# Two-layer transformer with squared-score attention, rotary attention and mixture-of-experts routing

A Trainium2 kernel in Tile, and a series of changes to it. Each change is traced through the code, then its result is given.

The kernel runs a two-layer network over eight sequences of 256 tokens, held as four groups of 512 rows. `attention0` does the first layer's attention; `second_half` then interleaves the first layer's networks for groups 1 to 3, rotary attention, top-two routing and the expert networks, with fixed pieces placed by step number through `at` and other pieces drawn from `queue`. PE does the matmuls and transposes into PSUM banks that `bank` hands out in rotation, and DVE and ACT evacuate them. Routed rows pass through the DRAM tiles `slots` and `answers` by DMA. Tile derives the waits from tile accesses and slot counts, and `tc.manual_schedule` holds PE to code order.

## The inputs

The reference program's inputs, by name, type and shape:

~~~text
L0_attn_hidden_states: float32 [8, 256, 128]
L0_attn_Wq: float32 [256, 128]
L0_attn_Wk: float32 [256, 128]
L0_attn_Wv: float32 [1024, 128]
L0_attn_Wo: float32 [128, 1024]
L0_attn_g_weight: float32 [64]
L0_ffn_gate_w: float32 [2, 128]
L0_ffn_w1: float32 [2, 128, 512]
L0_ffn_b1: float32 [2, 512]
L0_ffn_w2: float32 [2, 512, 128]
L0_ffn_b2: float32 [2, 128]
L0_ffn_sw1: float32 [128, 512]
L0_ffn_sb1: float32 [512]
L0_ffn_sw2: float32 [512, 128]
L0_ffn_sb2: float32 [128]
L1_attn_W_qkv: float32 [128, 384]
L1_attn_W_o: float32 [128, 128]
L1_ffn_Wg: float32 [8, 128]
L1_ffn_W1: float32 [8, 256, 128]
L1_ffn_W2: float32 [8, 256, 128]
L1_ffn_W3: float32 [8, 128, 256]
~~~

## The kernel

This version passes the check below. Parts that the changes do not touch are left out, as marked.

~~~python
import math
from contextlib import ExitStack
import numpy as np
import concourse.bass as bass
import concourse.tile as tile
from concourse import mybir
from concourse.masks import make_identity
from concourse._compat import with_exitstack
F32 = mybir.dt.float32
BF16 = mybir.dt.bfloat16
I32 = mybir.dt.int32
AF = mybir.ActivationFunctionType
ALU = mybir.AluOpType
AX = mybir.AxisListType
P = 128
B, T, D = 8, 256, 128
NT = B * T // P
TG = 4
NG = NT // TG
GW = TG * P
NH = 16
FD = 16
HD = 64
DH = 8
HID = 512
E, F = 8, 256
NFC = E * F // P
SN = 2 * TG + E - 1
SW = D + 2
SC = 3 * P
NEG = -1e30
LN_EPS = 1e-5
RMS_EPS = 1e-5
HEADS = [8 * f + 2 * i + j for f in range(2) for j in range(2) for i in range(4)]
S_GW, S_WG, S_B1, S_G = 0, 2, 10, 22
C_COS, C_SIN, C_M2, C_M4, C_TRI, C_TWO, C_SEL, C_ONE, C_LOW, C_FULL, C_TILE, C_DEST, C_END = 0, 256, 512, 514, 518, 582, 614, 742, 746, 748, 752, 767, 775
def shape_constants():
    half = DH // 2
    freqs = np.arange(half, dtype=np.float32) / np.float32(half)
    theta = np.float32(1.0) / np.float32(10000.0) ** freqs
    ang = np.arange(T, dtype=np.float32)[:, None] * theta[None, :]
    p = np.arange(P)
    c = np.zeros((P, C_END), np.float32)
    c[:, C_COS : C_COS + T] = np.cos(ang)[:, p % half].T
    sign = np.where(p % DH < half, -1.0, 1.0).astype(np.float32)
    c[:, C_SIN : C_SIN + T] = np.sin(ang)[:, p % half].T * sign[:, None]
    for j in range(2):
        c[:, C_M2 + j] = (p // FD) % 2 == j
    for j in range(4):
        c[:, C_M4 + j] = (p // DH) % 4 == (j + 1) % 4
        c[:, C_ONE + j] = p % 32 == 3 * j
    c[:, C_LOW] = p % 32 < DH
    c[:, C_LOW + 1] = p % 32 >= DH
    e = np.arange(E)
    c[:, C_TRI : C_TRI + E * E] = (e[None, :] < e[:, None]).reshape(1, -1)
    for j in range(2):
        c[j * HD : (j + 1) * HD, C_TWO + j] = 1.0
        c[p % 32 == j, C_SEL + j * HD : C_SEL + (j + 1) * HD] = 1.0
    c[:, C_FULL : C_FULL + TG] = P * np.arange(TG)
    c[:, C_TILE : C_TILE + SN] = np.arange(SN)
    tr = np.arange(2 * TG)
    c[:, C_DEST : C_DEST + 2 * TG] = 2 * ((tr // 2)[None, :] * P + p[:, None]) + tr % 2
    return c
# ... lines 64 to 83 left out
):
    nc = tc.nc
    early = ExitStack()
    dram = ctx.enter_context(tc.tile_pool(name="dram", bufs=1, space=bass.MemoryType.DRAM))
    cpool = ctx.enter_context(tc.tile_pool(name="const", bufs=1))
    xpool = ctx.enter_context(tc.tile_pool(name="x", bufs=6))
    gpool = ctx.enter_context(tc.tile_pool(name="group", bufs=2))
    hpool = ctx.enter_context(tc.tile_pool(name="hidden", bufs=4))
    spool = ctx.enter_context(tc.tile_pool(name="stat", bufs=4))
    first = ExitStack()
    w0pool = first.enter_context(tc.tile_pool(name="first", bufs=1, side="right"))
    layer0 = ExitStack()
    wpool = layer0.enter_context(tc.tile_pool(name="work", bufs=3))
    lpool = layer0.enter_context(tc.tile_pool(name="layer0", bufs=2))
    ps_a = early.enter_context(tc.tile_pool(name="ps_a", bufs=2, space=bass.MemoryType.PSUM))
    ps_m = early.enter_context(tc.tile_pool(name="ps_m", bufs=2, space=bass.MemoryType.PSUM))
    def m_bank(name):
        return ps_m.tile([P, 512], F32, tag="m", name=name)
    turns = [m_bank, m_bank]
    def bank(name):
        f = turns.pop(0)
        turns.append(f)
        return f(name)
    def load(src, cols, name, eng, pool=cpool):
        t = pool.tile([src.shape[0], cols], F32, tag=name, name=name, bufs=1)
        eng.dma_start(t, src)
        return t
    def load_x(g):
        t = xpool.tile([P, TG, D], F32, tag="x", name=f"x0_{g}")
        nc.sync.dma_start(
            t, x[g * GW : (g + 1) * GW, :].rearrange("(t p) d -> p t d", p=P)
        )
        return t
    def load_xt(g):
        t = lpool.tile([P, GW], F32, tag="xt", name=f"xt_{g}", bufs=NG)
        nc.sync.dma_start(t, xt[:, g * GW : (g + 1) * GW])
        return t
    xts = {0: load_xt(0)}
# ... lines 122 to 125 left out
    wo_raw = hpool.tile([P, 8 * D], F32, tag="hid", name="wo_raw")
    nc.scalar.dma_start(wo_raw, wo)
    xs = {0: load_x(0)}
    for g in range(1, NG):
        xts[g] = load_xt(g)
        xs[g] = load_x(g)
    w1_sb = load(w1, 3 * HID, "w1", nc.sync, w0pool)
    w2_sb = load(w2, 3 * HID, "w2", nc.sync, w0pool)
    b2_sb = load(b2, D, "b2", nc.gpsimd)
    wqkv_sb = load(wqkv, 3 * D, "wqkv", nc.gpsimd)
    wsw_sb = load(wsw, 2 * D, "wsw", nc.gpsimd)
    wo1_sb = load(wo1, D, "wo1", nc.gpsimd)
    ident = cpool.tile([P, P], F32, tag="ident", name="ident")
    make_identity(nc, ident)
    ident_bf = cpool.tile([P, P], BF16, tag="ident_bf", name="ident_bf")
    nc.vector.tensor_copy(ident_bf, ident)
    def blocks(name, inside, outside, lower):
        t = wpool.tile([P, SC], F32, tag="at", name=name)
# ... lines 144 to 155 left out
    causal = lpool.tile([P, 2 * P], F32, tag="causal", name="causal", bufs=1)
# ... lines 157 to 160 left out
    mask = cpool.tile([P, 4 * P], BF16, tag="mask", name="mask")
    for j in range(4):
        nc.vector.tensor_copy(mask[:, j * P : (j + 1) * P], neg[:, 0:P])
    before = cpool.tile([P, P], BF16, tag="before", name="before")
# ... lines 165 to 174 left out
    ones_bf = cpool.tile([P, P], BF16, tag="ones_bf", name="ones_bf")
    nc.gpsimd.memset(ones_bf, 1.0)
    slots = [
        dram.tile([SN * P, SW], F32, tag=f"slots{g}", name=f"slots{g}") for g in range(NG)
    ]
    answers = [
        dram.tile([2 * GW, D], F32, tag=f"answers{g}", name=f"answers{g}") for g in range(NG)
    ]
    empty = cpool.tile([P, SW], F32, tag="empty", name="empty")
    nc.gpsimd.memset(empty, 0.0)
    nc.gpsimd.memset(empty[:, D + 1 : D + 2], 1e6)
    for t in slots:
        nc.sync.dma_start(
            t.rearrange("(t p) w -> p t w", p=P),
            empty.unsqueeze(1).broadcast_to([P, SN, SW]),
        )
    def column(name, value):
        t = cpool.tile([P, 1], F32, tag=name, name=name)
        nc.gpsimd.memset(t, value)
        return t
# ... lines 195 to 197 left out
    wo_sb = lpool.tile([P, 8, D], F32, tag="wo", name="wo_sb", bufs=1)
    nc.vector.tensor_scalar_mul(
        wo_sb.rearrange("p c d -> p (c d)"), wo_raw, sml[:, S_G : S_G + 1]
    )
    ones3 = cpool.tile([3, 1], F32, tag="ones3", name="ones3")
    nc.gpsimd.memset(ones3, 1.0)
    b2col = cpool.tile([P, 1], F32, tag="b2col", name="b2col")
    gcol = cpool.tile([P, 1], F32, tag="gcol", name="gcol")
    gdiff = cpool.tile([P, P], F32, tag="gdiff", name="gdiff")
    def network_constants():
        pb = bank("pb")
        nc.tensor.matmul(pb[:, 0:1], b2_sb, ones3, start=True, stop=True)
        nc.vector.tensor_copy(b2col, pb[:, 0:1])
        nc.vector.tensor_sub(gcol, sml[:, S_GW : S_GW + 1], sml[:, S_GW + 1 : S_GW + 2])
        nc.vector.tensor_copy(gdiff, gcol.broadcast_to([P, P]))
    def transposed(src, name, eng, pbank=None, dst=None):
        pt = (pbank or bank)(f"pt_{name}")
        for t in range(TG):
            nc.tensor.transpose(pt[:, t * P : (t + 1) * P], src[:, t, :], ident)
        if dst is None:
            dst = gpool.tile([P, GW], F32, tag="xT", name=f"xT_{name}")
        if eng is nc.scalar:
            nc.scalar.copy(dst, pt)
        else:
            nc.vector.tensor_copy(dst, pt)
        return dst
    def layernorm(r, name, y=None):
        return scaled_rows(r, name, spreads(r, name), y)
    def spreads(r, name):
        n = r.shape[1]
        mv = spool.tile([P, n, 2], F32, tag="mv", name=f"mv_{name}")
        for t in range(n):
            st = spool.tile([P, 6], F32, tag="bn", name=f"bn_{name}_{t}")
            nc.vector.bn_stats(st, r[:, t, :])
            nc.vector.bn_aggr(mv[:, t, :], st)
        sd = spool.tile([P, n], F32, tag="sd", name=f"sd_{name}")
        nc.scalar.activation(sd, mv[:, :, 1], AF.Sqrt, bias=eps_ln)
        rs = spool.tile([P, n], F32, tag="rs", name=f"rs_{name}")
        nc.vector.reciprocal(rs, sd)
        return mv, rs
    def scaled_rows(r, name, spread, y=None):
        mv, rs = spread
        n = r.shape[1]
        if y is None:
            y = xpool.tile([P, n, D], F32, tag="x", name=f"x_{name}")
        for t in range(n):
            nc.vector.tensor_scalar(
                y[:, t, :],
                r[:, t, :],
                mv[:, t, 0:1],
                rs[:, t : t + 1],
                ALU.subtract,
                ALU.mult,
            )
        return y
    SQ_SCALE = 0.25 * math.sqrt(0.5)
    def attention0():
        two = cst[:, C_TWO : C_TWO + 32]
        sel = cst[:, C_SEL : C_SEL + P]
        xsum = spool.tile([P, B], F32, tag="xsum", name="xsum", bufs=1)
        vsum = spool.tile([P, 8, B], F32, tag="vsum", name="vsum", bufs=1)
        rsT = [
            lpool.tile([P, 512], F32, tag=f"rsT{i}", name=f"rsT{i}", bufs=1) for i in range(2)
# ... lines 261 to 264 left out
        def project(g):
            xT = xts[g]
            qTs[g] = lpool.tile([P, 2, GW], F32, tag="qT", name=f"qT_{g}")
            kTs[g] = gpool.tile([P, 4, GW], F32, tag="kT", name=f"kT_{g}")
            vs[g] = [
                hpool.tile([P, 2, NH * HD], F32, tag="hid", name=f"v_{g}_{s}") for s in range(2)
            ]
            def queries(f):
                pq = bank(f"pq_{g}_{f}")
                nc.tensor.matmul(
                    pq, wqk_sb[:, f * P : (f + 1) * P], xT, start=True, stop=True
                )
                nc.scalar.copy(qTs[g][:, f, :], pq)
            def keys(f):
                pk = bank(f"pk_{g}_{f}")
                nc.tensor.matmul(
                    pk, wqk_sb[:, (2 + f) * P : (3 + f) * P], xT, start=True, stop=True
                )
                for j in range(2):
                    nc.vector.tensor_scalar_mul(
                        kTs[g][:, 2 * f + j, :], pk, cst[:, C_M2 + j : C_M2 + j + 1]
                    )
            def values(t, hf):
                pv = bank(f"pv_{g}_{t}_{hf}")
                w = slice(hf * 512, (hf + 1) * 512)
                nc.tensor.matmul(
                    pv, xT[:, t * P : (t + 1) * P], wv_sb[:, w], start=True, stop=True
                )
                nc.scalar.copy(vs[g][t // 2][:, t % 2, w], pv)
            out = []
            for hf in range(2):
                out += [(queries, hf), (keys, hf), (values, 0, hf), (values, 1, hf)]
            out += [(values, t, hf) for hf in range(2) for t in (2, 3)]
            return out
        def sums():
# ... lines 300 to 318 left out
        def scores(n):
# ... lines 320 to 322 left out
            ps = ps_q.tile([P, 4, 512], F32, tag="q", name=f"s_{n}")
            rows = [slice(32 * i, 32 * i + 32) for i in range(4)]
            for i, r in enumerate(rows):
                nc.tensor.matmul(
# ... lines 327 to 340 left out
            at = wpool.tile([P, 4, SC], F32, tag="at", name=f"at_{n}")
            nc.scalar.activation(at, ps[:, :, 0:SC], AF.Square, bias=rt_half, scale=SQ_SCALE)
            nc.vector.scalar_tensor_tensor(
                at[:, :, 0 : 2 * P],
# ... lines 345 to 351 left out
        def attend0(n):
            b, s = n // 4, n % 4
            at, v = ats.pop(n), vs[b // 2][b % 2]
            py = ps_a.tile([P, 2, 2, P], F32, tag="a", name=f"py_{n}")
            for cc in range(2):
                for part in range(2):
                    for hh in range(2):
# ... lines 359 to 369 left out
                        else:
                            nc.tensor.matmul(
                                py[o, cc, 1],
                                v[:, 1, w],
                                at[:, i, P : 2 * P],
                                start=False,
                                stop=True,
                            )
            y = lpool.tile([P, 2, 2, P], F32, tag="y", name=f"y_{n}", bufs=11)
# ... lines 379 to 384 left out
            y2 = lpool.tile([P, 512], F32, tag="y2", name=f"y2_{n}", bufs=4)
# ... lines 386 to 388 left out
        def norms(b):
# ... lines 390 to 394 left out
            st = lpool.tile([P, 512], F32, tag="st", name=f"st_{b}", bufs=1)
            nc.vector.transpose(st, pm)
            sd = spool.tile([P, 16, 2], F32, tag="sdr", name=f"sdr_{b}")
# ... lines 398 to 406 left out
            rs = lpool.tile([P, 512], F32, tag="rs", name=f"rs_{b}", bufs=1)
            nc.vector.transpose(rs, rt)
            rs0[b] = rs
        def spread(b):
            rows = dram.tile([2, 4, 512], F32, tag="norms", name=f"nr_{b}", bufs=2)
            t = lpool.tile([P, 4, 512], F32, tag="bc", name=f"bc_{b}")
            for j in range(2):
                nc.sync.dma_start(rows[j], rs0[b][j:P:32, :])
            for j in range(2):
                nc.sync.dma_start(
                    t[j * HD : (j + 1) * HD], rows[j : j + 1].broadcast_to([HD, 4, 512])
                )
            for s in range(4):
                rs0[b, s] = t[:, s, :]
        def scaled(b, s):
            if b == B - 1:
                pb = bank(f"pbc_{b}{s}")
                r = slice(32 * s, 32 * s + 32)
                nc.tensor.matmul(pb, sel[r, :], rs0[b][r, :], start=True, stop=True)
            else:
                pb = rs0[b, s]
            yn = ys.pop(4 * b + s)
            nc.vector.tensor_mul(yn, yn, pb)
            ys[b, s] = yn.rearrange("p (c t) -> p c t", c=2)
        def outputs(b, q):
# ... lines 432 to 443 left out
            if t == 0:
                rs0["r", g] = gpool.tile([P, TG, D], F32, tag="r", name=f"r0_{g}")
# ... lines 446 to 449 left out
        def drain():
            t = [hpool.tile([P, 4, GW], F32, tag="hid", name=f"f0_{i}") for i in range(2)]
            at = {"x0T": t[0][:, 0, :], "x1T": t[0][:, 1, :]}
            ring = [t[0][:, 2, :], t[0][:, 3, :], t[1][:, 0, :], t[1][:, 1, :]]
            used, ps = {"hq": 0, "ps": 0}, []
            def buf(name, _):
                if name in at:
                    return at[name]
                used["hq"] += 1
                return ring[used["hq"] % 4]
            def pbank(_):
                if not ps:
                    ps.append(ps_q.tile([P, 4, 512], F32, tag="q", name="pf0"))
                used["ps"] += 1
                return ps[0][:, used["ps"] % 3, :]
# ... lines 465 to 509 left out
    def ffn0(g, buf, pbank, obank, even):
        got, hq = {}, {}
        def turn():
            got["x"] = transposed(xs[g], f"f{g}", nc.scalar)
        def split():
            pd = bank(f"pd_{g}")
            nc.tensor.matmul(pd, gdiff, got["x"], start=True, stop=True)
            got[0] = buf("x0T", g)
            nc.vector.scalar_tensor_tensor(
                got[0], pd, 0.0, got["x"], ALU.is_ge, ALU.mult
            )
            got[1] = buf("x1T", g)
            nc.gpsimd.tensor_sub(got[1], got["x"], got[0])
        def up(n):
            k = (8 + n) % 12
            ph = pbank(f"ph_{g}_{n}")
            nc.tensor.matmul(
                ph,
                w1_sb[:, k * P : (k + 1) * P],
                got[("x", 0, 1)[n // 4]],
                start=True,
                stop=True,
            )
            h = hq[n] = buf("hq", f"{g}_{n}")
            bias = sml[:, S_B1 + k : S_B1 + k + 1]
            if even(n):
                nc.scalar.activation(h, ph, AF.Relu, bias=bias)
            else:
                nc.vector.tensor_scalar(h, ph, bias, 0.0, ALU.add, ALU.max)
        def down(n):
            k = (8 + n) % 12
            if n == 0:
                got["o"] = obank(f"pf_{g}")
            nc.tensor.matmul(
                got["o"],
                w2_sb[:, k * P : (k + 1) * P],
                hq.pop(n),
                start=(n == 0),
                stop=(n == 11),
            )
        def back():
            got["y"] = buf("hq", f"{g}_y")
            nc.scalar.activation(got["y"], got["o"], AF.Identity, bias=b2col)
        def ended():
            pt = pbank(f"pb_{g}")
            for t in range(TG):
                w = slice(t * P, (t + 1) * P)
                nc.tensor.transpose(pt[:, w], got["y"][:, w], ident)
            r = got["r"] = gpool.tile([P, TG, D], F32, tag="r", name=f"r1_{g}")
            nc.vector.tensor_add(r, pt.rearrange("p (t d) -> p t d", t=TG), xs[g])
            got["s"] = spreads(r, f"f{g}")
        def normed():
            xs[g] = scaled_rows(got["r"], f"f{g}", got["s"])
        out = [(turn,), (split,), (up, 0), (up, 1)]
        for n in range(2, 12):
            out += [(up, n), (down, n - 2)]
        return out + [(down, 10), (down, 11), (back,), (ended,), (normed,)]
    def in_line(lists):
        out = lists[0][:4]
        for i, pieces in enumerate(lists):
            body, ends = pieces[4:-2], pieces[-2:]
            if i + 1 < len(lists):
                after = lists[i + 1]
                body = body[:-4] + after[0:1] + body[-4:] + after[1:3]
                ends = ends[:1] + after[3:4] + ends[1:]
            out += body + ends
        return out
    def mid(name, g):
        return midpool.tile(
            [P, GW], F32, tag=name, name=f"{name}_{g}", bufs=3 if name == "hq" else 1
        )
    def o_bank(name):
        return ps_o.tile([P, 512], F32, tag="o", name=name)
    def a_bank(name):
        return ps_a.tile([P, 2, T], F32, tag="a", name=name).rearrange("p a t -> p (a t)")
    def q_bank(name):
        return ps_q.tile([P, 2, 512], F32, tag="q", name=name)[:, 0, :]
    def mid_done():
        nonlocal mpool
        mid_pools.close()
        first.close()
        mpool = ctx.enter_context(tc.tile_pool(name="layer2", bufs=2, side="right", reuse_waits="tile"))
        turns.append(o_bank)
    slot, later = [0], None
    def second_half():
        fixed, queue = {}, []
        def at(s, *piece):
            fixed.setdefault(s, []).append(piece)
        nonlocal later
        later = at
        qms, prs, aug, ysb, yTs, pas, state, rs = {}, {}, {}, {}, {}, {}, {}, {}
        low, high = cst[:, C_LOW : C_LOW + 1], cst[:, C_LOW + 1 : C_LOW + 2]
        maxima = [
            lpool.tile([P, 2, P], F32, tag=f"mx{i}", name=f"mx{i}", bufs=1) for i in range(2)
# ... lines 604 to 607 left out
        for i in range(2):
            t = lpool.tile([P, TG, NH, 32], F32, tag=f"vaug{i}", name=f"vaug{i}", bufs=1)
            nc.gpsimd.memset(t, 1.0)
            vaug.append(t)
        rows = [slice(32 * i, 32 * i + 32) for i in range(4)]
        def pairs(name):
            return [
                ps_q.tile([P, 2, 512], F32, tag="q", name=f"{name}_{h}") for h in range(2)
            ]
        def inputs(g):
            rot = {}
            def turn():
                rot["x"] = transposed(xs[g], f"b{g}", nc.scalar)
                qT = lpool.tile([P, 2, GW], F32, tag="rq", name=f"rq_{g}")
                kT = gpool.tile([P, 4, GW], F32, tag="kT", name=f"kr_{g}")
                state[g] = qT, kT, vaug[g % 2]
            def rotated(n, part):
# ... lines 625 to 629 left out
                t = lpool.tile([P, 2, T], F32, tag="part", name=f"part_{g}_{n}{part}")
# ... lines 631 to 639 left out
                if part == 1:
                    full = lpool.tile([P, GW], F32, tag="rk", name=f"rk_{g}_{n}", bufs=1)
# ... lines 642 to 645 left out
            def masked(n):
# ... lines 647 to 650 left out
                else:
                    for j in range(4):
# ... lines 653 to 658 left out
                        )
            def values():
                pv = bank(f"pw_{g}")
                for t in range(TG):
# ... lines 663 to 673 left out
            s = 12 * g - 12
            at(s, turn)
            for n in range(2):
                at(s + 1 + 2 * n, rotated, 1 - n, 0)
                at(s + 1 + 2 * n, rotated, 1 - n, 1)
                at(s + 2 + 2 * n, masked, 1 - n)
            at(s + 6, values)
        def largest(b, part):
            qT, kT, _ = state[b // 2]
            c = (b % 2) * T
            ps = pairs(f"sa_{b}{part}")
            js = slice(0, 4) if part == 0 else slice(2 * part - 2, 2 * part)
            n_low = (3, 2, 1)[part]
            q = slice(c, c + P) if part == 0 else slice(c + P, c + T)
            k = slice(c, c + P) if part == 0 else slice(c, c + T)
            for i, r in enumerate(rows):
                o = ps[i // 2][:, i % 2, :]
                nc.tensor.matmul(
                    o.rearrange("p (j k) -> p j k", j=js.stop - js.start)[:, :n_low, :],
                    qT[r, 0, q],
                    kT[r, js.start : js.start + n_low, k],
                    start=True,
                    stop=False,
                )
            for i, r in enumerate(rows):
                if part == 1:
                    break
                o = ps[i // 2][:, i % 2, :]
                nc.tensor.matmul(
                    o.rearrange("p (j k) -> p j k", j=js.stop - js.start)[:, n_low, :],
                    qT[r, 1, q],
                    kT[r, 3, k],
                    start=False,
                    stop=False,
                )
            for i in range(4):
                o = ps[i // 2][:, i % 2, :]
                if part == 0:
                    nc.tensor.matmul(o, ident_bf, mask, start=False, stop=True)
                else:
                    nc.tensor.matmul(
                        o.rearrange("p (j k) -> p j k", j=2)[:, :, P : 2 * P],
                        ident_bf,
                        mask[:, 0 : 2 * P].rearrange("p (j k) -> p j k", j=2),
                        start=False,
                        stop=True,
                    )
            mx = maxima[b % 2][:, min(part, 1), :].rearrange("p (i r) -> p i r", r=32)
            for h in range(2):
                nc.vector.tensor_reduce(
                    mx[:, 2 * h : 2 * h + 2, 3 * js.start : 3 * js.stop - 2 : 3],
                    ps[h].rearrange("p i (j k) -> p i j k", j=js.stop - js.start),
                    AX.X,
                    ALU.max,
                    negate=True,
                )
        def turn_maxima(b):
# ... lines 731 to 734 left out
            qms[b] = lpool.tile([P, 2, T], F32, tag="qm", name=f"qm_{b}")
# ... lines 736 to 744 left out
        def weights(b, part):
# ... lines 746 to 748 left out
            n = 2 if part < 2 else 4
            k = slice(c, c + P) if part < 2 else slice(c + P, c + T)
            q = slice(0, T) if part < 2 else slice(P, T)
            wd = T if part < 2 else P
            for jj in range(n):
# ... lines 754 to 762 left out
            pr = hpool.tile([P, 4, 512], F32, tag="hid", name=f"pr_{b}{part}")
# ... lines 764 to 778 left out
        def attend1(b, j):
            va = state[b // 2][2]
            t, jp, jj = 2 * (b % 2), j // 2, j % 2
            if jj == 0:
                pas[b] = ps_a.tile([P, 2, T], F32, tag="a", name=f"pa_{b}{jp}")
# ... lines 784 to 795 left out
            if j == 0:
                ysb[b] = lpool.tile([P, 4, T], F32, tag="ya", name=f"ya_{b}", bufs=1)
            if jj == 1:
                nc.scalar.copy(ysb[b][:, 2 * jp : 2 * jp + 2, :], pa)
        def turned(b, q):
# ... lines 801 to 806 left out
            den = spool.tile([P, NH, 1], F32, tag="den", name=f"den_{b}{q}")
            nc.vector.reciprocal(den, heads[:, :, DH : DH + 1])
            if q == 0:
                aug[b] = lpool.tile([P, 2, D], F32, tag="y1", name=f"y1_{b}")
# ... lines 811 to 815 left out
        def back1(b):
            y = aug.pop(b)
            pt = bank(f"pyu_{b}")
            for q in range(2):
                nc.tensor.transpose(pt[:, q * P : (q + 1) * P], y[:, q, :], ident)
            yTs[b] = lpool.tile([P, T], F32, tag="y1T", name=f"y1T_{b}")
            nc.scalar.copy(yTs[b], pt[:, :T])
        def ended1(b):
# ... lines 824 to 834 left out
            if s == 0:
                rs[g] = gpool.tile([P, TG, D], F32, tag="r", name=f"r2_{g}")
# ... lines 837 to 839 left out
                xs[g][:, 2 * s : 2 * s + 2, :],
            )
            if s == 1:
                at(6 * (b + 2) + 4, normed1, g, spreads(rs[g], f"b{g}"))
        def normed1(g, spread):
            pay = [
                route.tile([P, TG, SW], F32, tag=f"pay{r}", name=f"pay{g}{r}") for r in range(2)
            ]
            xs[g] = scaled_rows(rs[g], f"b{g}", spread, pay[0][:, :, 0:D])
            nc.scalar.copy(pay[1][:, :, 0:D], xs[g])
            routed(g, pay, 12 * g + 22)
        nets, slot_is = {}, {}
        def routed(g, pay, s):
            turn, scores, chances, count, places = gates(g, xs[g], pay)
            def placed():
                slot_is[g], nets[g] = places()
            late = g == NG - 1
            for i, piece in zip((1, 2, 3, 4, 5) if late else (2, 3, 4, 5, 7), (turn, scores, count, placed, chances)):
                at(s + i, piece)
            for t in range(TG):
                at(s + (6 + t // 2 if late else 8 + t), sent, g, pay, t)
            at(s + (9 if late else 12), begun, g)
        def sent(g, pay, t):
            for r in range(2):
                i = nc.gpsimd.indirect_dma_start(
                    out=slots[g],
                    out_offset=bass.IndirectOffsetOnAxis(
                        ap=slot_is[g][:, t, r : r + 1], axis=0
                    ),
                    in_=pay[r][:, t, :],
                    in_offset=None,
                )
                apart(i, f"slots{g}")
        def begun(g):
            pieces = networks(g, nets[g])
            i = max(len(queue) - 8, 0)
            queue[i:i] = pieces[:2]
            queue.extend(pieces[2:] if i else [(None,)] * 4 + pieces[2:])
        for g in range(NG):
            inputs(g)
        for b in range(B):
            at(6 * (b + 1) + 5, turned, b, 0)
            at(6 * (b + 1) + 5, turned, b, 1)
            at(6 * (b + 2) + 2, back1, b)
            at(6 * (b + 2) + 3, ended1, b)
        queue += in_line(
            [ffn0(g, mid, bank, o_bank, lambda _: slot[0] % 2 == 0) for g in range(1, NG)]
        )
        s = -14
        while s < 6 * B or fixed or queue:
            slot[0] = s
            b, k = s // 6, s % 6
            if s == FREE:
                mid_done()
            if s == LATE:
                turns.extend([a_bank, q_bank, q_bank])
            if 0 <= b < B:
# ... lines 897 to 905 left out
            if s < FREE and left:
                ends = [i for i, f in enumerate(queue) if f[0].__name__ == "normed"]
                n = -(-(ends[0] + 1) // (12 * (NG - len(ends)) - 13 - s))
            elif s < LATE:
                n = 2 - s % 2
            elif s < LAST:
# ... lines 912 to 921 left out
    def gates(g, x3, pay):
        got = {}
        def turn():
            dst = route.tile([P, GW], F32, tag="gT", name=f"gT_{g}", bufs=1)
            got["xT"] = transposed(x3, f"g{g}", nc.scalar, dst=dst)
        def scores():
            pg = bank(f"pe_{g}")
            for t in range(TG):
                nc.tensor.matmul(
                    pg[:, E * t : E * (t + 1)],
                    got["xT"][:, t * P : (t + 1) * P],
                    sml[:, S_WG : S_WG + E],
                    start=True,
                    stop=True,
                )
            got["ranks"] = ranks(g, pg)
        def count():
            got["counts"] = counts(g, got["ranks"][2])
        return (
            turn,
            scores,
            lambda: chances(g, *got["ranks"], pay),
            count,
            lambda: places(g, got["counts"], got["ranks"][3]),
        )
    def ranks(g, pg):
        s = spool.tile([P, TG, E], F32, tag="gs", name=f"gs_{g}")
# ... lines 949 to 952 left out
        gt = spool.tile(shape, F32, tag="gt", name=f"gt_{g}", bufs=1)
        nc.vector.tensor_tensor(gt, other, own, ALU.is_gt)
        ge = spool.tile(shape, F32, tag="ge", name=f"ge_{g}", bufs=1)
# ... lines 956 to 963 left out
        rank = spool.tile([P, TG, E], F32, tag="rank", name=f"rank_{g}")
        nc.vector.tensor_reduce(rank, gt, AX.X, ALU.add)
        chosen = route.tile([P, TG + 1, E], BF16, tag="chosen", name=f"chosen_{g}")
        nc.gpsimd.memset(chosen[:, TG, :], 0.0)
        nc.vector.tensor_single_scalar(chosen[:, 0:TG, :], rank, 2.0, op=ALU.is_lt)
        ranked = route.tile([P, TG, 2, E], F32, tag="ranked", name=f"ranked_{g}")
        for n in range(2):
            nc.vector.tensor_single_scalar(ranked[:, :, n, :], rank, float(n), op=ALU.is_equal)
        return s, rank, chosen, ranked
    def chances(g, s, rank, chosen, ranked, pay):
        top = spool.tile([P, TG, 1], F32, tag="top", name=f"top_{g}")
        nc.vector.tensor_reduce(top, s, AX.X, ALU.max)
        nc.vector.tensor_sub(s, s, top.broadcast_to([P, TG, E]))
        ex = spool.tile([P, TG, E], F32, tag="ex", name=f"ex_{g}")
        nc.scalar.activation(ex, s, AF.Exp)
        num = spool.tile([P, TG, E], F32, tag="num", name=f"num_{g}")
        nc.vector.scalar_tensor_tensor(num, rank, 2.0, ex, ALU.is_lt, ALU.mult)
        den = spool.tile([P, TG, 1], F32, tag="gden", name=f"gden_{g}")
        nc.vector.tensor_reduce(den, num, AX.X, ALU.add)
        rec = spool.tile([P, TG, 1], F32, tag="grec", name=f"grec_{g}")
        nc.vector.reciprocal(rec, den)
        gt = spool.tile([P, TG, E], F32, tag="gate", name=f"gate_{g}")
        nc.vector.tensor_mul(gt, num, rec.broadcast_to([P, TG, E]))
        w = spool.tile([P, TG, 2, E], F32, tag="gw", name=f"gw_{g}")
        nc.vector.tensor_mul(w, ranked, gt.unsqueeze(2).broadcast_to([P, TG, 2, E]))
        for n in range(2):
            nc.vector.tensor_reduce(pay[n][:, :, D : D + 1], w[:, :, n, :], AX.X, ALU.add)
            nc.vector.tensor_copy(
                pay[n][:, :, D + 1], cst[:, C_DEST + n : C_DEST + 2 * TG : 2]
            )
    def counts(g, chosen):
        n = TG
        pc = bank(f"pc1_{g}")
        pcv = pc[:, : E * (n + 1)].rearrange("p (t e) -> p t e", e=E)
        nc.tensor.matmul(
            pc[:, : E * (n + 1)],
# ... lines 1000 to 1004 left out
        for t in range(n):
            nc.tensor.matmul(
                pcv[:, t + 1 :, :],
                ones_bf,
                chosen[:, t : t + 1, :].broadcast_to([P, n - t, E]),
                start=False,
                stop=(t == n - 1),
            )
        return pcv
    def places(g, pcv, ranked):
        n = TG
        cnt = spool.tile([P, n + 1, E], F32, tag="cnt", name=f"cnt_{g}", bufs=1)
        nc.vector.tensor_copy(cnt, pcv)
        q = spool.tile([P, E, n], F32, tag="cq", name=f"cq_{g}", bufs=1)
        nc.vector.tensor_tensor(
            q,
            cnt[:, n, :].unsqueeze(2).broadcast_to([P, E, n]),
            cst[:, C_FULL : C_FULL + n].unsqueeze(1).broadcast_to([P, E, n]),
            ALU.is_gt,
        )
        tiles = spool.tile([P, E], F32, tag="tiles", name=f"tiles_{g}", bufs=1)
        nc.vector.tensor_reduce(tiles, q, AX.X, ALU.add)
        w = spool.tile([P, E, E], F32, tag="cw", name=f"cw_{g}", bufs=1)
        nc.vector.tensor_tensor(
            w,
            tiles.unsqueeze(1).broadcast_to([P, E, E]),
            cst[:, C_TRI : C_TRI + E * E].rearrange("p (a b) -> p a b", a=E),
            ALU.mult,
        )
        base = spool.tile([P, E], F32, tag="base", name=f"base_{g}", bufs=1)
        nc.vector.tensor_reduce(base, w, AX.X, ALU.add)
        place = spool.tile([P, n, E], F32, tag="place", name=f"place_{g}", bufs=1)
        nc.vector.scalar_tensor_tensor(
            place,
            base.unsqueeze(1).broadcast_to([P, n, E]),
            float(P),
            cnt[:, 0:n, :],
            ALU.mult,
            ALU.add,
        )
        pick2 = spool.tile([P, n, 2, E], F32, tag="pick2", name=f"pick2_{g}", bufs=1)
        nc.vector.tensor_tensor(
            pick2, ranked, place.unsqueeze(2).broadcast_to([P, n, 2, E]), ALU.mult
        )
        slot = spool.tile([P, n, 2], F32, tag="slot", name=f"slot_{g}", bufs=1)
        nc.vector.tensor_reduce(slot, pick2, AX.X, ALU.add)
        slot_i = spool.tile([P, n, 2], I32, tag="slot_i", name=f"slot_i_{g}", bufs=2)
        nc.vector.tensor_copy(slot_i, slot)
        nc.vector.tensor_add(base, base, tiles)
        u = spool.tile([P, SN, E], F32, tag="cu", name=f"cu_{g}", bufs=1)
        nc.vector.tensor_tensor(
            u,
            base.unsqueeze(1).broadcast_to([P, SN, E]),
            cst[:, C_TILE : C_TILE + SN].unsqueeze(2).broadcast_to([P, SN, E]),
            ALU.is_le,
        )
        nets = spool.tile([P, SN], F32, tag="nets", name=f"nets_{g}", bufs=1)
        nc.vector.tensor_reduce(nets, u, AX.X, ALU.add)
        nets_i = spool.tile([P, SN], I32, tag="nets_i", name=f"nets_i_{g}", bufs=3)
        nc.vector.tensor_scalar_min(nets_i, nets, float(E - 1))
        return slot_i, nets_i
    def apart(i, group):
        tc.declare_no_dep(i.ins, group=group, reason="each row is written once")
        tc.add_to_no_dep_group(group, i.ins)
    def networks(g, nets_i):
# ... lines 1070 to 1072 left out
        def fetch(c):
            k = min(TG, SN - c * TG)
            xg[c] = mpool.tile([P, TG, SW], F32, tag="xg", name=f"xg_{g}{c}", bufs=3)
            nc.sync.dma_start(
                xg[c][:, :k, :],
                slots[g][c * GW : c * GW + k * P, :].rearrange("(t p) w -> p t w", p=P),
            )
        def turn_in(c):
# ... lines 1081 to 1084 left out
            xT[c] = mpool.tile([P, GW], F32, tag="xTs", name=f"xTs_{g}{c}")
            if slot[0] % 2 == 0 and slot[0] < LATE:
                nc.scalar.copy(xT[c][:, : k * P], pt[:, : k * P])
            else:
                nc.vector.tensor_copy(xT[c][:, : k * P], pt[:, : k * P])
            gs[c] = spool.tile([P, TG], F32, tag="gs4", name=f"gs4_{g}{c}")
            nc.gpsimd.tensor_copy(gs[c][:, :k], xg[c][:, :k, D])
            di[c] = spool.tile([P, TG], I32, tag="di", name=f"di_{g}{c}")
# ... lines 1093 to 1095 left out
        def up(i):
            net[i] = nc.values_load(
                nets_i[0:1, i : i + 1],
                engines=[mybir.EngineType.PE],
                min_val=0,
                max_val=E - 1,
                skip_runtime_bounds_check_because="a count of at most 8, and no more than 7",
            )
            ph = bank(f"pg_{g}{i}")
# ... lines 1105 to 1111 left out
            h[i] = mpool.tile([P, F], F32, tag="hg", name=f"hg_{g}{i}", bufs=4)
            sl = mpool.tile([P, F], F32, tag="sl", name=f"sg_{g}{i}")
            if slot[0] < LATE:
                nc.scalar.activation(sl, ph[:, 0:F], AF.Tanh, scale=0.5)
                nc.vector.scalar_tensor_tensor(sl, sl, 1.0, ph[:, 0:F], ALU.add, ALU.mult)
# ... lines 1117 to 1122 left out
        def turn(m):
            k = min(2, SN - 2 * m)
            pt = bank(f"pt_{g}{m}")
            for a in range(k):
                for c in range(2):
                    w = slice((2 * a + c) * P, (2 * a + c + 1) * P)
                    nc.tensor.transpose(pt[:, w], h[2 * m + a][:, c * P : (c + 1) * P], ident)
            hT[m] = mpool.tile([P, 4, P], F32, tag="hT", name=f"hT_{g}{m}")
            nc.scalar.copy(
                hT[m][:, : 2 * k].rearrange("p a q -> p (a q)"), pt[:, : 2 * k * P]
            )
        def down(m):
            k = min(2, SN - 2 * m)
            po = bank(f"pd1_{g}{m}")
            yg = mpool.tile([P, 2, D], F32, tag="yg", name=f"yg_{g}{m}", bufs=3)
# ... lines 1138 to 1149 left out
            for a in range(k):
                i = 2 * m + a
                c, t = i // TG, i % TG
                gt = gs[c][:, t : t + 1]
                if a == 0 and slot[0] >= LATE:
                    nc.vector.tensor_scalar_mul(yg[:, a, :], po[:, a * P : (a + 1) * P], gt)
                else:
# ... lines 1157 to 1179 left out
            if m - 2 >= 0:
                out.append((down, m - 2))
        return out
    def joined(g):
        got = {}
        def fetched():
            y = got["y"] = mpool.tile([P, TG, 2, D], F32, tag="yb", name=f"yb_{g}")
            a = answers[g].rearrange("(t p r) d -> p t r d", t=TG, r=2)
            if g < NG - 1:
                nc.sync.dma_start(y, a)
            else:
                for t in range(TG):
                    nc.sync.dma_start(y[:, t], a[:, t])
        def added(ts):
            r, y = got["y"][:, ts, 0, :], got["y"][:, ts, 1, :]
            nc.vector.tensor_add(r, r, y)
            nc.vector.tensor_add(r, r, xs[g][:, ts, :])
        def spread(ts):
            got["s", ts.start] = spreads(got["y"][:, ts, 0, :], f"o{g}{ts.start}")
        def stored(ts):
            y = scaled_rows(
                got["y"][:, ts, 0, :], f"o{g}", got["s", ts.start], got["y"][:, ts, 1, :]
            )
            nc.sync.dma_start(
                out[g * GW + ts.start * P : g * GW + ts.stop * P, :].rearrange(
                    "(t p) d -> p t d", p=P
                ),
                y,
            )
        s = slot[0] + 3 - slot[0] % 2
        later(s, fetched)
        if g < NG - 1:
            for i, f in enumerate((added, spread, stored)):
                later(s + (2 + 2 * i if s < LATE else 1 + i), f, slice(0, TG))
        else:
            for h in range(2):
                for f in (added, spread, stored):
                    later(s + 1, f, slice(2 * h, 2 * h + 2))
    with (
        layer0,
        tc.tile_pool(name="ps_q", bufs=1, space=bass.MemoryType.PSUM) as ps_q,
        tc.manual_schedule(engines={mybir.EngineType.PE}),
    ):
        attention0()
    early.close()
    mid_pools = ExitStack()
    route = ctx.enter_context(tc.tile_pool(name="route", bufs=3, reuse_waits="tile"))
    e12_sb = load(e12, 2 * E * F, "e12", nc.sync, route).rearrange("p (e f) -> p e f", e=E)
    e3_sb = load(e3, E * F, "e3", nc.sync, route).rearrange("p (e d) -> p e d", e=E)
    lpool = ctx.enter_context(tc.tile_pool(name="layer1", bufs=2, reuse_waits="tile"))
    midpool = mid_pools.enter_context(tc.tile_pool(name="mid", bufs=1, side="right", reuse_waits="tile"))
    ps_q = ctx.enter_context(tc.tile_pool(name="ps_q", bufs=2, space=bass.MemoryType.PSUM, reuse_waits="tile"))
    ps_a = ctx.enter_context(tc.tile_pool(name="ps_a", bufs=1, space=bass.MemoryType.PSUM, reuse_waits="tile"))
    ps_m = ctx.enter_context(tc.tile_pool(name="ps_m", bufs=2, space=bass.MemoryType.PSUM, reuse_waits="tile"))
    ps_o = ctx.enter_context(tc.tile_pool(name="ps_o", bufs=1, space=bass.MemoryType.PSUM, reuse_waits="tile"))
    mpool = None
    FREE, LATE, LAST = 24, 6 * (B + 1), 6 * (B + 1) + 14
    with tc.manual_schedule(engines={mybir.EngineType.PE}):
        second_half()
_ORDER = [
    "x",
    "xt",
    "wqk",
    "wv",
# ... lines 1244 to 1255 left out
def laid_out(i):
    def chunks(w, n):
        return w.reshape(n, P, -1).transpose(1, 0, 2).reshape(P, -1)
# ... lines 1259 to 1265 left out
    return {
# ... lines 1267 to 1271 left out
        "small": np.concatenate(
            [
# ... lines 1274 to 1276 left out
                np.tile(i["L0_attn_g_weight"], 2)[:, None],
# ... lines 1278 to 1290 left out
def kernel(**inputs):
# ... lines 1292 to 1296 left out
    for name in _ORDER:
        a = np.ascontiguousarray(given[name])
        arrays[f"in_{name}"] = a
        args.append(
            nc.dram_tensor(
                f"in_{name}", a.shape, mybir.dt.from_np(a.dtype), kind="ExternalInput"
            ).ap()
        )
    args.append(nc.dram_tensor("out_0", (B * T, D), F32, kind="ExternalOutput").ap())
    with tile.TileContext(nc) as tc:
        network(tc, *args)
    r = run_bass_kernel_spmd(nc, [arrays], core_ids=[0])
    return r.results[0]["out_0"].reshape(B, T, D)
~~~

## The check

Each version is built for the chip and then run in the instruction-level simulator with its race detector on. The run must end, and the outputs must be finite and agree with the reference within bounds. A version can fail by a data race (a PSUM bank conflict among them), a semaphore race, a deadlock, NaN or inf, wrong values, a read of memory that it has not written, or a refusal by the build. The simulator fills memory that was never written with NaN and refuses most reads of bytes that still belong to an earlier tile. Tile gives a tile its slot at its first write; tiles of one tag take their slots in the order in which the code first writes them, while other ready work may be reordered; a deadlock over slots is found when the kernel is built.

## Change 1, to the kernel above

~~~diff
--- before.py
+++ after.py
@@ -843,7 +843,7 @@
                 at(6 * (b + 2) + 4, normed1, g, spreads(rs[g], f"b{g}"))
         def normed1(g, spread):
             pay = [
-                route.tile([P, TG, SW], F32, tag=f"pay{r}", name=f"pay{g}{r}") for r in range(2)
+                route.tile([P, TG, SW], F32, tag=f"pay{r}", name=f"pay{g}{r}", bufs=4) for r in range(2)
             ]
             xs[g] = scaled_rows(rs[g], f"b{g}", spread, pay[0][:, :, 0:D])
             nc.scalar.copy(pay[1][:, :, 0:D], xs[g])
@@ -1010,11 +1010,11 @@
                 start=False,
                 stop=(t == n - 1),
             )
-        return pcv
-    def places(g, pcv, ranked):
-        n = TG
         cnt = spool.tile([P, n + 1, E], F32, tag="cnt", name=f"cnt_{g}", bufs=1)
         nc.vector.tensor_copy(cnt, pcv)
+        return cnt
+    def places(g, cnt, ranked):
+        n = TG
         q = spool.tile([P, E, n], F32, tag="cq", name=f"cq_{g}", bufs=1)
         nc.vector.tensor_tensor(
             q,
~~~

The change gives each `pay` tag four buffers in `route` and moves the copy of `pcv` into `cnt` from `places` to the end of `counts`. Two things are to be checked: whether the larger `route` pool fits in SBUF beside the other open pools, and whether the single `cnt` slot is written only after the last matmul into `pcv` and the previous group's reads in `places`.

A `pay` tile is `[P, TG, SW]` in F32, 4 × 130 × 4 = 2080 bytes per partition, so a fourth buffer on two tags adds 4160 bytes. The printed tags of `route` then come to 43 KiB; `layer1` takes 44, `hidden` 32, `layer2` 31, `group` 24, `x` 12, `const` 10 and `stat` 9. That is about 205 KiB, and the SBUF page of the Trainium skill leaves 208 KiB of a partition usable. Before `mid_done`, `first` and `mid` hold 22 KiB in place of `layer2`. The larger pool fits.

The copy now follows the loop whose last matmul into `pcv` has `t == n - 1`. DVE reads the bank that PE wrote, so Tile makes it wait for all of them.

`cnt` has `bufs=1`. `routed` puts `count` at steps 26, 38, 50 and 61 and `placed` at 27, 39, 51 and 62. The reads of `cnt` for `q` and `place` therefore stand in the code before the next group's write, and the slot is released in time. `got["counts"]` hands `cnt` on to `places`.

Verdict: it passes the check.

Result: the version passed the check.

## Change 2, to the kernel above

~~~diff
--- before.py
+++ after.py
@@ -1200,7 +1200,7 @@
             y = scaled_rows(
                 got["y"][:, ts, 0, :], f"o{g}", got["s", ts.start], got["y"][:, ts, 1, :]
             )
-            nc.sync.dma_start(
+            (nc.sync, nc.scalar)[ts.start // 2 % 2].dma_start(
                 out[g * GW + ts.start * P : g * GW + ts.stop * P, :].rearrange(
                     "(t p) d -> p t d", p=P
                 ),
~~~

The change makes `stored` choose the issuing queue of its output DMA from `ts.start`, so a slice that starts at 2 goes out on `nc.scalar`. Two things are to be checked: whether the DMA on `nc.scalar` waits for the `scaled_rows` writes to `y`, and whether the two halves of the last group cover disjoint rows of `out`.

`stored` is called with `slice(0, TG)` for groups 0 to 2, where `ts.start // 2 % 2` is 0 and the queue stays `nc.sync`. The last group passes `slice(0, 2)`, index 0, and `slice(2, 4)`, index 1, so one DMA moves to `nc.scalar`. Its source is the `y` that `scaled_rows` returns, `got["y"][:, ts, 1, :]`, written by two `tensor_scalar` instructions on DVE. Tile records those writes against the tile and gives the reader a wait on DVE whichever engine issues it. The DMA page of the Trainium skill says that such a wait is taken by the issuing sequencer before dispatch, and that ACT may issue plain copies. The bytes are in place when the DMA starts.

For g = 3, `g * GW` is 1536. The first half covers rows 1536 to 1791, the second rows 1792 to 2047, and `out` has `B * T` = 2048 rows. No row is named twice, so the two queues need no order between them, and each half still follows its own `scaled_rows`.

Verdict: it passes the check.

Result: the version passed the check.

## Change 3, to the kernel above

~~~diff
--- before.py
+++ after.py
@@ -1189,7 +1189,7 @@
                 nc.sync.dma_start(y, a)
             else:
                 for t in range(TG):
-                    nc.sync.dma_start(y[:, t], a[:, t])
+                    (nc.sync, nc.scalar)[t % 2].dma_start(y[:, t], a[:, t])
         def added(ts):
             r, y = got["y"][:, ts, 0, :], got["y"][:, ts, 1, :]
             nc.vector.tensor_add(r, r, y)
~~~

The change alternates the last group's four DMAs from `answers[g]` into `y` between `nc.sync` and `nc.scalar`. Two things are to be checked: whether the DMAs on both queues wait until every write into `answers[g]` has landed, and whether `added` waits for the slices of `y` that it reads from both queues.

`answers[g]` is a tile of the pool `dram`, and `fetched` reads it through `a`. The loop runs for g = 3 only: t = 0 and 2 go out on `nc.sync`, t = 1 and 3 on `nc.scalar`. Tile attaches the dependency to the tile that is read, so each of the four DMAs waits for the earlier writes into `answers[g]`, whichever sequencer issues it. The DMA page of the Trainium skill says that a shared queue does not order a dependent DMA and that the full completion count does. The single queue therefore gave no protection that is lost here.

Each DMA fills its own `y[:, t]`, 2 × 128 × 4 = 1024 bytes per partition, from its own 256 rows of `answers[g]`, so the queues never touch the same bytes. `fetched` is at step s and `added` at s + 1, with `slice(0, 2)` and then `slice(2, 4)`. Each call reads one slice landed by `nc.sync` and one by `nc.scalar`, both recorded as writers of `y`. DVE's first `tensor_add` waits for both completions, and the sum reads landed data.

Verdict: it passes the check.

Result: the version passed the check.

## Change 4, on top of change 2

~~~diff
--- before.py
+++ after.py
@@ -677,7 +677,7 @@
                 at(s + 1 + 2 * n, rotated, 1 - n, 0)
                 at(s + 1 + 2 * n, rotated, 1 - n, 1)
                 at(s + 2 + 2 * n, masked, 1 - n)
-            at(s + 6, values)
+            at(s + 2, values)
         def largest(b, part):
             qT, kT, _ = state[b // 2]
             c = (b % 2) * T
@@ -1189,7 +1189,7 @@
                 nc.sync.dma_start(y, a)
             else:
                 for t in range(TG):
-                    nc.sync.dma_start(y[:, t], a[:, t])
+                    (nc.sync, nc.scalar)[t % 2].dma_start(y[:, t], a[:, t])
         def added(ts):
             r, y = got["y"][:, ts, 0, :], got["y"][:, ts, 1, :]
             nc.vector.tensor_add(r, r, y)
@@ -1210,7 +1210,7 @@
         later(s, fetched)
         if g < NG - 1:
             for i, f in enumerate((added, spread, stored)):
-                later(s + (2 + 2 * i if s < LATE else 1 + i), f, slice(0, TG))
+                later(s + 2 + 2 * i, f, slice(0, TG))
         else:
             for h in range(2):
                 for f in (added, spread, stored):
~~~

The change runs `values` at `s + 2`, alternates the last group's fetches between `nc.sync` and `nc.scalar`, and spaces `added`, `spread` and `stored` two steps apart. Two things are to be checked: whether every `attend1` read of group `g - 2` from `vaug[g % 2]` comes before `values` writes group g there, and whether `added` waits for the fetches into `y` from both queues.

`values` fills `vaug[g % 2]` for all four `t`, and `attend1` reads it as `state[b // 2][2]`; batches 2g - 4 and 2g - 3 used the same tile. `inputs` has s = 12g - 12, so `values` moves from 12g - 6 to 12g - 10. `turned` of batch 2g - 3 stands at 6 * (2g - 2) + 5 = 12g - 7 and takes `ysb[b]`, which `attend1` fills up to `j` = 3. `ya` has one slot, so that filling follows `turned` of the batch before, at 12g - 13. The new step falls among these reads: for g = 3, batch 3 is turned at 29 and `values` now writes at 26, where it stood at 30.

`vaug` holds tiles written in place, so no slot guards them. Tile keeps code order between conflicting accesses to one tile, so the remaining `attend1` calls wait for the new write and multiply batch 3's weights by group 3's values. Batch 1 meets the same at step 14. Nothing races; the numbers are wrong.

`added` reads slices of the one tile `y`, whose writers on both queues Tile records, so that place holds.

Verdict: it gives wrong values.

Result: the version gave wrong values.

~~~text
output 0 (8, 256, 128): relative error 4.571e-01 (under 2e-2 is asked for); farthest at (3, 107, 58): -1.4015527963638306 for 4.034295558929443
~~~
